# Zero rows of the expert-sorted token buffer `xs`: late per-expert padding replaced by a fill of the whole buffer during the first attention phase

A Trainium2 kernel in raw Bass, reviewed for correctness before it was run.

## The reference

~~~python
import numpy as np
import jax
import jax.numpy as jnp
def _softmax(x, axis=-1):
    return jax.nn.softmax(x, axis=axis)
def _gelu(x):
    return jax.nn.gelu(x, approximate=True)
def _silu(x):
    return jax.nn.silu(x)
def _sigmoid(x):
    return jax.nn.sigmoid(x)
def _layernorm(x, axis=-1, eps=1e-05):
    m = jnp.mean(x, axis=axis, keepdims=True)
    v = jnp.var(x, axis=axis, keepdims=True)
    return (x - m) / jnp.sqrt(v + eps)
def _scatter_add(tgt, idx, src, axis=0):
    return tgt.at[idx].add(src)
def _segment_sum(src, seg, n):
    return jax.ops.segment_sum(src, seg, n)
kernel_name = 'mk_seq_postln_d2_jaxref_r8_eef2ee'
def setup_inputs(seed: int=0):
    np.random.seed(seed)
    _w = jnp.asarray
    def _L0_attn_setup():
        import jax, jax.numpy as jnp
        import numpy as np
        DIM = 128
        HEADS = 16
        HEAD_DIM = 64
        WINDOW = 64
        key = jax.random.key(seed)
        ks = jax.random.split(key, 9)
        s = lambda fan_in: 1.0 / np.sqrt(fan_in)
        x = jax.random.normal(ks[0], (2, 256, DIM), dtype=jnp.float32)
        W1 = jax.random.uniform(ks[1], (DIM, DIM), jnp.float32, -s(DIM), s(DIM))
        b1 = jax.random.uniform(ks[2], (DIM,), jnp.float32, -s(DIM), s(DIM))
        W2 = jax.random.uniform(ks[3], (DIM, DIM), jnp.float32, -s(DIM), s(DIM))
        b2 = jax.random.uniform(ks[4], (DIM,), jnp.float32, -s(DIM), s(DIM))
        Wg = jax.random.uniform(ks[5], (3 * HEADS * HEAD_DIM, DIM), jnp.float32, -s(DIM), s(DIM))
        bg = jax.random.uniform(ks[6], (3 * HEADS * HEAD_DIM,), jnp.float32, -s(DIM), s(DIM))
        Wo = jax.random.uniform(ks[7], (DIM, HEADS * HEAD_DIM), jnp.float32, -s(HEADS * HEAD_DIM), s(HEADS * HEAD_DIM))
        bo = jax.random.uniform(ks[8], (DIM,), jnp.float32, -s(HEADS * HEAD_DIM), s(HEADS * HEAD_DIM))
        return {'x': x, 'W1': W1, 'b1': b1, 'W2': W2, 'b2': b2, 'Wg': Wg, 'bg': bg, 'Wo': Wo, 'bo': bo}
    _L0_attn_in = _L0_attn_setup()
    def _L0_ffn_setup():
        import jax, jax.numpy as jnp
        import numpy as np
        B, L, D = (4, 64, 128)
        E, TOP_K = (16, 4)
        F = 4 * D
        key = jax.random.key(seed)
        ks = jax.random.split(key, 6)
        scale = 0.02
        return {'x': jax.random.normal(ks[0], (B, L, D), jnp.float32), 'keys': jax.random.normal(ks[1], (E, D), jnp.float32), 'w1': jax.random.normal(ks[2], (E, F, D), jnp.float32) * scale, 'b1': jnp.zeros((E, F), jnp.float32), 'w2': jax.random.normal(ks[3], (E, D, F), jnp.float32) * scale, 'b2': jnp.zeros((E, D), jnp.float32), 'rw': jax.random.normal(ks[4], (E, D), jnp.float32) * scale, 'rb': jnp.zeros((E,), jnp.float32)}
    _L0_ffn_in = _L0_ffn_setup()
    def _L1_attn_setup():
        import jax, jax.numpy as jnp
        import numpy as np
        DIM = 128
        HEADS = 16
        HEAD_DIM = DIM // HEADS
        RANK = 16
        LORA_ALPHA = 1
        SCALING = LORA_ALPHA / RANK
        SCALE = HEAD_DIM ** (-0.5)
        B, N = (8, 128)
        def _lora_linear(x, W, A, Blo, bias=None):
            y = x @ W.T + x @ A.T @ Blo.T * SCALING
            if bias is not None:
                y = y + bias
            return y
        def _split_heads(t, b, n):
            return t.reshape(b, n, HEADS, HEAD_DIM).transpose(0, 2, 1, 3)
        key = jax.random.key(seed)
        ks = jax.random.split(key, 15)
        s = 1.0 / np.sqrt(DIM)
        inp = {'x': jax.random.normal(ks[0], (B, N, DIM), jnp.float32), 'Wq': jax.random.normal(ks[1], (DIM, DIM), jnp.float32) * s, 'Wk': jax.random.normal(ks[2], (DIM, DIM), jnp.float32) * s, 'Wv': jax.random.normal(ks[3], (DIM, DIM), jnp.float32) * s, 'Wo': jax.random.normal(ks[4], (DIM, DIM), jnp.float32) * s, 'bo': jnp.zeros((DIM,), jnp.float32), 'Aq': jax.random.normal(ks[5], (RANK, DIM), jnp.float32) * s, 'Bq': jax.random.normal(ks[6], (DIM, RANK), jnp.float32) * s, 'Ak': jax.random.normal(ks[7], (RANK, DIM), jnp.float32) * s, 'Bk': jax.random.normal(ks[8], (DIM, RANK), jnp.float32) * s, 'Av': jax.random.normal(ks[9], (RANK, DIM), jnp.float32) * s, 'Bv': jax.random.normal(ks[10], (DIM, RANK), jnp.float32) * s, 'Ao': jax.random.normal(ks[11], (RANK, DIM), jnp.float32) * s, 'Bo': jax.random.normal(ks[12], (DIM, RANK), jnp.float32) * s}
        return inp
    _L1_attn_in = _L1_attn_setup()
    def _L1_ffn_setup():
        import jax, jax.numpy as jnp
        import numpy as np
        from jax import lax
        T, B, I, M, O = (32, 64, 128, 128, 128)
        def _xavier(key, shape):
            fan_out, fan_in = shape
            limit = float(np.sqrt(6.0 / (fan_in + fan_out)))
            return jax.random.uniform(key, shape, jnp.float32, -limit, limit)
        key = jax.random.key(seed)
        ks = jax.random.split(key, 9)
        x = jax.random.normal(ks[0], (T, B, I), jnp.float32)
        return {'x': x, 'wf': _xavier(ks[1], (M, I)), 'uf': _xavier(ks[2], (M, M)), 'bf': jnp.zeros((M,), jnp.float32), 'wi': _xavier(ks[3], (M, I)), 'ui': _xavier(ks[4], (M, M)), 'bi': jnp.zeros((M,), jnp.float32), 'wc': _xavier(ks[5], (M, I)), 'uc': _xavier(ks[6], (M, M)), 'bc': jnp.zeros((M,), jnp.float32), 'wo': _xavier(ks[7], (O, I)), 'uo': _xavier(ks[8], (O, M)), 'bo': jnp.zeros((O,), jnp.float32), 'in_c': jnp.zeros((M,), jnp.float32)}
    _L1_ffn_in = _L1_ffn_setup()
    _d = {'L0_attn_x': _L0_attn_in['x'], 'L0_attn_W1': _L0_attn_in['W1'], 'L0_attn_b1': _L0_attn_in['b1'], 'L0_attn_W2': _L0_attn_in['W2'], 'L0_attn_b2': _L0_attn_in['b2'], 'L0_attn_Wg': _L0_attn_in['Wg'], 'L0_attn_bg': _L0_attn_in['bg'], 'L0_attn_Wo': _L0_attn_in['Wo'], 'L0_attn_bo': _L0_attn_in['bo'], 'L0_ffn_keys': _L0_ffn_in['keys'], 'L0_ffn_w1': _L0_ffn_in['w1'], 'L0_ffn_b1': _L0_ffn_in['b1'], 'L0_ffn_w2': _L0_ffn_in['w2'], 'L0_ffn_b2': _L0_ffn_in['b2'], 'L0_ffn_rw': _L0_ffn_in['rw'], 'L0_ffn_rb': _L0_ffn_in['rb'], 'L1_attn_Wq': _L1_attn_in['Wq'], 'L1_attn_Wk': _L1_attn_in['Wk'], 'L1_attn_Wv': _L1_attn_in['Wv'], 'L1_attn_Wo': _L1_attn_in['Wo'], 'L1_attn_bo': _L1_attn_in['bo'], 'L1_attn_Aq': _L1_attn_in['Aq'], 'L1_attn_Bq': _L1_attn_in['Bq'], 'L1_attn_Ak': _L1_attn_in['Ak'], 'L1_attn_Bk': _L1_attn_in['Bk'], 'L1_attn_Av': _L1_attn_in['Av'], 'L1_attn_Bv': _L1_attn_in['Bv'], 'L1_attn_Ao': _L1_attn_in['Ao'], 'L1_attn_Bo': _L1_attn_in['Bo'], 'L1_ffn_wf': _L1_ffn_in['wf'], 'L1_ffn_uf': _L1_ffn_in['uf'], 'L1_ffn_bf': _L1_ffn_in['bf'], 'L1_ffn_wi': _L1_ffn_in['wi'], 'L1_ffn_ui': _L1_ffn_in['ui'], 'L1_ffn_bi': _L1_ffn_in['bi'], 'L1_ffn_wc': _L1_ffn_in['wc'], 'L1_ffn_uc': _L1_ffn_in['uc'], 'L1_ffn_bc': _L1_ffn_in['bc'], 'L1_ffn_wo': _L1_ffn_in['wo'], 'L1_ffn_uo': _L1_ffn_in['uo'], 'L1_ffn_bo': _L1_ffn_in['bo'], 'L1_ffn_in_c': _L1_ffn_in['in_c']}
    _x0 = _d['L0_attn_x']
    _d['L0_attn_x'] = jax.random.normal(jax.random.fold_in(jax.random.key(seed), 1), (16, 256, 128), dtype=_x0.dtype)
    del _x0
    return _d
def reference(L0_attn_x, L0_attn_W1, L0_attn_b1, L0_attn_W2, L0_attn_b2, L0_attn_Wg, L0_attn_bg, L0_attn_Wo, L0_attn_bo, L0_ffn_keys, L0_ffn_w1, L0_ffn_b1, L0_ffn_w2, L0_ffn_b2, L0_ffn_rw, L0_ffn_rb, L1_attn_Wq, L1_attn_Wk, L1_attn_Wv, L1_attn_Wo, L1_attn_bo, L1_attn_Aq, L1_attn_Bq, L1_attn_Ak, L1_attn_Bk, L1_attn_Av, L1_attn_Bv, L1_attn_Ao, L1_attn_Bo, L1_ffn_wf, L1_ffn_uf, L1_ffn_bf, L1_ffn_wi, L1_ffn_ui, L1_ffn_bi, L1_ffn_wc, L1_ffn_uc, L1_ffn_bc, L1_ffn_wo, L1_ffn_uo, L1_ffn_bo, L1_ffn_in_c):
    def _L0_attn_ref(x, W1, b1, W2, b2, Wg, bg, Wo, bo):
        import jax, jax.numpy as jnp
        import numpy as np
        DIM = 128
        HEADS = 16
        HEAD_DIM = 64
        WINDOW = 64
        b, n, _ = x.shape
        h = jax.nn.silu(x @ W1.T + b1) @ W2.T + b2
        qkv = h @ Wg.T + bg
        q, k, v = jnp.split(qkv, 3, axis=-1)
        reshape = lambda t: t.reshape(b, n, HEADS, HEAD_DIM).transpose(0, 2, 1, 3)
        q, k, v = (reshape(q), reshape(k), reshape(v))
        dots = jnp.einsum('bhid,bhjd->bhij', q, k) * HEAD_DIM ** (-0.5)
        i = jnp.arange(n)[:, None]
        j = jnp.arange(n)[None, :]
        mask = j >= i + WINDOW
        dots = jnp.where(mask, -jnp.inf, dots)
        attn = jax.nn.softmax(dots, axis=-1)
        out = jnp.einsum('bhij,bhjd->bhid', attn, v)
        out = out.transpose(0, 2, 1, 3).reshape(b, n, HEADS * HEAD_DIM)
        return out @ Wo.T + bo
    def _L0_ffn_ref(x, keys, w1, b1, w2, b2, rw, rb):
        import jax, jax.numpy as jnp
        import numpy as np
        B, L, D = (4, 64, 128)
        E, TOP_K = (16, 4)
        F = 4 * D
        diff = x[:, :, None, :] - keys
        dist2 = jnp.sum(diff * diff, axis=-1)
        logits = -dist2 + jnp.einsum('bld,ed->ble', x, rw) + rb
        topv, topi = jax.lax.top_k(logits, TOP_K)
        w = jax.nn.softmax(topv, axis=-1)
        hidden = jax.nn.gelu(jnp.einsum('bld,efd->blef', x, w1) + b1, approximate=False)
        exp_out = jnp.einsum('blef,edf->bled', hidden, w2) + b2
        sel = jnp.take_along_axis(exp_out, topi[..., None], axis=2)
        fused = jnp.sum(w[..., None] * sel, axis=2)
        return fused
    def _L1_attn_ref(x, Wq, Wk, Wv, Wo, bo, Aq, Bq, Ak, Bk, Av, Bv, Ao, Bo):
        import jax, jax.numpy as jnp
        import numpy as np
        DIM = 128
        HEADS = 16
        HEAD_DIM = DIM // HEADS
        RANK = 16
        LORA_ALPHA = 1
        SCALING = LORA_ALPHA / RANK
        SCALE = HEAD_DIM ** (-0.5)
        B, N = (8, 128)
        def _lora_linear(x, W, A, Blo, bias=None):
            y = x @ W.T + x @ A.T @ Blo.T * SCALING
            if bias is not None:
                y = y + bias
            return y
        def _split_heads(t, b, n):
            return t.reshape(b, n, HEADS, HEAD_DIM).transpose(0, 2, 1, 3)
        b, n, c = x.shape
        q = _split_heads(_lora_linear(x, Wq, Aq, Bq), b, n)
        k = _split_heads(_lora_linear(x, Wk, Ak, Bk), b, n)
        v = _split_heads(_lora_linear(x, Wv, Av, Bv), b, n)
        attn = jnp.einsum('bhnd,bhmd->bhnm', q, k) * SCALE
        attn = jax.nn.softmax(attn, axis=-1)
        out = jnp.einsum('bhnm,bhmd->bhnd', attn, v)
        out = out.transpose(0, 2, 1, 3).reshape(b, n, c)
        return _lora_linear(out, Wo, Ao, Bo, bias=bo)
    def _L1_ffn_ref(x, wf, uf, bf, wi, ui, bi, wc, uc, bc, wo, uo, bo, in_c):
        import jax, jax.numpy as jnp
        import numpy as np
        from jax import lax
        T, B, I, M, O = (32, 64, 128, 128, 128)
        def _xavier(key, shape):
            fan_out, fan_in = shape
            limit = float(np.sqrt(6.0 / (fan_in + fan_out)))
            return jax.random.uniform(key, shape, jnp.float32, -limit, limit)
        batch = x.shape[1]
        c0 = jnp.broadcast_to(in_c, (batch, in_c.shape[0]))
        def step(c, xt):
            ft = jax.nn.sigmoid(xt @ wf.T + c @ uf.T + bf)
            it = jax.nn.sigmoid(xt @ wi.T + c @ ui.T + bi)
            gt = jnp.tanh(xt @ wc.T + c @ uc.T + bc)
            c = ft * c + it * gt
            return (c, None)
        c_final, _ = lax.scan(step, c0, x)
        h = jnp.tanh(jnp.einsum('tbi,oi->tbo', x, wo) + c_final @ uo.T + bo)
        return h
    x = L0_attn_x
    x = _layernorm(x + _L0_attn_ref(x, L0_attn_W1, L0_attn_b1, L0_attn_W2, L0_attn_b2, L0_attn_Wg, L0_attn_bg, L0_attn_Wo, L0_attn_bo), axis=-1)
    x = _layernorm(x + _L0_ffn_ref(x, L0_ffn_keys, L0_ffn_w1, L0_ffn_b1, L0_ffn_w2, L0_ffn_b2, L0_ffn_rw, L0_ffn_rb), axis=-1)
    x = _layernorm(x + _L1_attn_ref(x, L1_attn_Wq, L1_attn_Wk, L1_attn_Wv, L1_attn_Wo, L1_attn_bo, L1_attn_Aq, L1_attn_Bq, L1_attn_Ak, L1_attn_Bk, L1_attn_Av, L1_attn_Bv, L1_attn_Ao, L1_attn_Bo), axis=-1)
    x = _layernorm(x + _L1_ffn_ref(x, L1_ffn_wf, L1_ffn_uf, L1_ffn_bf, L1_ffn_wi, L1_ffn_ui, L1_ffn_bi, L1_ffn_wc, L1_ffn_uc, L1_ffn_bc, L1_ffn_wo, L1_ffn_uo, L1_ffn_bo, L1_ffn_in_c), axis=-1)
    return x
_drawn_inputs = setup_inputs
def setup_inputs(seed=0):
    import zlib
    import numpy as np
    out = dict(_drawn_inputs(seed))
    spreads = {'L0_ffn_b1': (0.0, 0.304),
     'L0_ffn_b2': (0.0, 0.1),
     'L0_ffn_rb': (0.0, 0.8),
     'L1_attn_bo': (0.0, 0.1),
     'L1_ffn_bf': (0.0, 0.756),
     'L1_ffn_bi': (0.0, 0.672),
     'L1_ffn_bc': (0.0, 0.1),
     'L1_ffn_bo': (0.0, 0.1),
     'L1_ffn_in_c': (0.0, 0.8)}
    factors = {'L0_attn_W1': 8.0,
     'L0_attn_b1': 7.587,
     'L0_ffn_rw': 8.0,
     'L1_attn_Aq': 8.0,
     'L1_attn_Bq': 8.0,
     'L1_attn_Ak': 8.0,
     'L1_attn_Bk': 8.0,
     'L1_attn_Av': 8.0,
     'L1_attn_Bv': 8.0,
     'L1_attn_Ao': 8.0,
     'L1_attn_Bo': 8.0}
    for name, (base, spread) in spreads.items():
        noise = np.random.default_rng([zlib.crc32(name.encode()), seed]).standard_normal(out[name].shape)
        drawn = base * np.exp(spread * noise) if base else spread * noise
        out[name] = jnp.asarray(drawn.astype(out[name].dtype))
    for name, factor in factors.items():
        out[name] = (out[name] * factor).astype(out[name].dtype)
    return out
~~~

## The kernel before

This version passed the check below.

Parts that the change does not touch are left out, as marked.

~~~python
import concourse.bass as bass
from concourse import mybir
from contextlib import ExitStack
DT = mybir.dt
fp32, bf16, i32, u32 = DT.float32, DT.bfloat16, DT.int32, DT.uint32
ACT = mybir.ActivationFunctionType
ALU = mybir.AluOpType
B, N, D = 16, 256, 128
TOK = B * N
TT = N // 128
H, DH = 16, 64
PAIRS = H // 2
WINDOW = 64
SCALE0 = DH ** -0.5
E, TOPK, F = 16, 4, 512
FC = F // 128
H1, DH1 = 16, 8
SCALE1 = DH1 ** -0.5
RANK, LORA = 16, 1.0 / 16
NPART = 3
MROW = 64
NMAX = NPART * H // 2
BIG = 1.0e30
EPS = 1e-5
GT = 128
CAP = TOK + GT
DUMMY = E * CAP
NT = (TOK * TOPK + E * (GT - 1)) // GT
NT += -NT % 4
ROWS = DUMMY + GT
WA = F + FC
WB = FC * D + D
WCOLS = WA + WB
def batch_loop(eng, front, end, back, body):
    for b in range(front):
        body(b)
    with eng.Fori(front, end) as b:
        body(b)
    for b in range(end, end + back):
        body(b)
class Tally:
    FULL = 3
    def __init__(self, offsets):
        self.offsets = offsets
    def before(self, b, k=0):
# ... lines 46 to 49 left out
        return sum(t for c, n, t in takes_place if (c, n) < (b, k))
def attention_loop(eng, body):
    for b in range(-3, 3):
        body(b, b % 3)
    with eng.Fori(0, 3) as i:
        for k in range(3):
            body(3 * i + (3 + k), k)
# ... lines 57 to 74 left out
def build(nc, t, out):
    ctx = ExitStack()
    with ctx:
        def sb(name, shape, dt=fp32, c=ctx):
            return c.enter_context(nc.sbuf_tensor(name, shape, dt))
        def sem(name):
            return ctx.enter_context(nc.semaphore(name))
        psum = ctx.enter_context(nc.psum_tensor("psum", [128, 8 * 512], fp32))
        bank = [psum[:, i * 512:(i + 1) * 512] for i in range(8)]
        ident = sb("ident", [128, 128])
        x_all = sb("x_all", [128, B * TT, D])
        wall = sb("wall", [128, E, WCOLS])
        posf_all = sb("posf_all", [128, B * TT * TOPK])
        pos_all = sb("pos_all", [128, B * TT * TOPK], u32)
        gate_all = sb("gate_all", [128, B, TT * TOPK])
        count = sb("count", [128, E])
        first_row = sb("first_row", [128, E])
        cnt_i = sb("cnt_i", [128, E], i32)
        ntile = sb("ntile", [128, E])
        ncum = sb("ncum", [128, E])
        delta = sb("delta", [128, E])
        tile_no = sb("tile_no", [128, 2])
        past = sb("past", [128, E])
        skip = sb("skip", [128, E])
        ended = sb("ended", [128, 2, E])
        before_e = sb("before_e", [128, 2, E])
        tile_e = sb("tile_e", [128, 2])
        tile_s = sb("tile_s", [128, 2])
        used = sb("used", [128, 2])
        plan2 = sb("plan2", [128, 2, 2], i32)
        pad_at = sb("pad_at", [128, E], i32)
        plan = sb("plan", [1, 512], i32)
        zrow = sb("zrow", [128, D])
        minus_half = sb("minus_half", [128, 8])
        a = ExitStack()
        wg = sb("wg", [128, 3 * H * DH], c=a)
        wo = sb("wo", [128, PAIRS, D], c=a)
        w1 = sb("w1", [128, D], c=a)
        w2 = sb("w2", [128, D], c=a)
        cols = sb("cols", [128, 3 + 2 * PAIRS], c=a)
        bv = sb("bv", [128, H * DH], c=a)
        hT = sb("hT", [128, TOK], c=a)
        h1 = sb("h1", [128, 2, 512], c=a)
        hV = sb("hV", [128, N], c=a)
        qT = sb("qT", [128, PAIRS, N], c=a)
        kT = sb("kT", [128, PAIRS, N], c=a)
        V = sb("V", [128, TT, H * DH], c=a)
        band = sb("band", [128, TT, N], c=a)
        shifted = sb("shifted", [128, 2, TT, 2, N], c=a)
        least = sb("least", [128, 2, 4], c=a)
        P = sb("P", [128, 2, TT, 2, N], c=a)
        rowsum = sb("rowsum", [128, 2, 4], c=a)
        rinv = sb("rinv", [128, 2, 4], c=a)
        PT = sb("PT", [128, 2, 2, 2 * N], c=a)
        OT = sb("OT", [128, 2, N], c=a)
# ... lines 130 to 186 left out
        xg = sb("xg", [128, 4, D], c=e2)
        xgT = sb("xgT", [128, 4, GT], c=e2)
        wA = sb("wA", [128, 4, WA], c=e2)
        wB = sb("wB", [128, 4, WB], c=e2)
        hid = sb("hid", [128, 4, FC, GT], c=e2)
        yrow = sb("yrow", [128, 4, D], c=e2)
        e2.close()
# ... lines 194 to 215 left out
        st2 = sb("st2", [128, 8, 6])
        mv2 = sb("mv2", [128, 4, 8, 2])
        rstd2 = sb("rstd2", [128, 4, 8])
        nh2 = sb("nh2", [128, 4, 8])
        ve2 = sb("ve2", [128, 4, 8])
        shift2 = sb("shift2", [128, 4, 8])
        u2 = sb("u2", [128, 8])
        UP = [psum[:, 0:1024], psum[:, 1024:2048]]
        TI, DN = [bank[4], bank[7]], [bank[5], bank[6]]
        S0, S1, PTA, PTB, OTB, J, Y, M = bank
        xs = nc.dram_tensor("xs", (ROWS, D), fp32, kind="Internal").ap()
        ys = nc.dram_tensor("ys", (NT * GT, D), fp32, kind="Internal").ap()
        qkd = nc.dram_tensor("qkd", (2, NPART, 128, N), bf16, kind="Internal").ap()
        plan_d = nc.dram_tensor("plan_d", (128, 4), i32, kind="Internal").ap()
        names = """w_in xT_in0 xT_in1 xT_in2 xT_in3 wg_in rest_in x_in wall_in cst cst2 went_on hA_mm hA_act hB_mm h_ready
            qk_mm q_ev k_ev v_mm v_ev hv_ready
            scores shifted_ready exps rinv_ready pn_ready pn1_ready pt_mm ptA_ev ptB_ev pv_mm ot_ev wo_mm yT_ev
            m_y var_ready pow_ready x1c_ready m_x x1T_ready m_l mask_ready m_r pos_ready xsq_ready x1_kept scat exp_w top_ready
            ksq_ready rmat_ready a_done plan_ready zrow_ready plan_out plan_in pad_in
            b2_mm xg_in0 xg_in1 xg_in2 xg_in3 tin_mm xgT_ready wA_ready wB_ready up_mm hid_ready dn_mm yrow_ready ys_out
            cw_in lora_mm c_set cleared st_full exps1 s_full max_done pv_full o_free full0 full1 free0 free1 a1_ready parts_ready
            qkd_out stk rows_clear nm_ready x2_ready x2_kept x3_ready x3_kept gate_act scan_done
            yk_in comb_done var2_ready pow2_ready posc_ready state_mm state_ready h_pre h_pre_last last_sum var3_ready pow3_ready scale_ready h_act fin_ready out_done""".split()
        s = {n: sem(n) for n in names}
        def pair(b, p, off=0):
            return 8 * b + (p + off)
        def is_pair(b, p, off):
            return 0 <= 8 * b + p + off < 8 * B if isinstance(b, int) else True
        def is_batch(b, off):
            return 0 <= b + off < B if isinstance(b, int) else True
        def need(eng, name, n):
            if not isinstance(n, int) or n > 0:
                eng.wait_ge(s[name], n)
        def need_alone(eng, name, n):
            if not isinstance(n, int) or n > 0:
                eng.wait_ge(s[name], n)
                eng.sem_inc(s["went_on"], 1)
        GROUPS = B // 4
        def group(c):
            return [x[:, 8 * c:8 * c + 8, :].rearrange("q (k i) d -> q k i d", i=TT) for x in (xo_all, x_all)]
        def per_batch(v):
            return v[:, :, :].rearrange("q (o i) d -> q o i d", o=1).to_broadcast([128, 4, TT, D])
        def has(b, off):
            return 0 <= b + off < B if isinstance(b, int) else True
        PRODUCTS = [(0, 0), (0, 1), (0, 2), (1, 0), (1, 1), (2, 0)]
        NSTK = len(PRODUCTS) + NPART
        TO3, TMB, QK, TOT, VP, TO0, WO = (1, 0), (0, 0), (0, 1), (1, 1), (0, 2), (1, 2), (0, 3)
        GB, TMA, TO1, TX, GA, TO2 = (1, 3), (1, 4), (0, 5), (1, 5), (0, 4), (0, 6)
        tally = [Tally([(0,), (2,), (1,), (-1,), (-2,), (0,), (0,)]), Tally([(-1,), (-1,), (0,), (-2,), (1,), (3, -1)])]
        TOS = [TO3, TO0, TO1, TO2]
        ST = psum[:, 0:1024]
        SB = [bank[2], bank[3], bank[4]]
        OB, MIS = bank[5], [bank[6], bank[7]]
        def shared(use):
            return MIS[use[0]]
        def need_full(eng, b, use):
            need(eng, f"full{use[0]}", tally[use[0]].before(b, use[1] + 1))
        def need_free(eng, b, use, done=0):
            need(eng, f"free{use[0]}", tally[use[0]].before(b, use[1] + done))
        def quad(b, p):
            return (-1, 3) if p < 2 else (0, p // 2 - 1)
        def is_tile(i, p, off):
            return 0 <= 4 * i + p + off < NT if isinstance(i, int) else True
        def pad(eng, e):
            at = eng.value_load(pad_at[0:1, e:e + 1], min_val=0, max_val=DUMMY) if e < E else DUMMY
            eng.dma_start(xs[bass.ds(at, GT), :], zrow[:, :]).then_inc(s["pad_in"], 16)
        block = ctx.enter_context(nc.Block())
        NCH = TOK // 512
        @block.sync
        def _(sp):
            def load(dst, src, signal):
                dst = dst[:, :, :] if len(dst.shape) == 3 else dst[:, :]
                sp.dma_start(dst, t[src]).then_inc(s[signal], 16)
            for dst, src in ((w1, "w1T"), (w2, "w2T"), (cols, "colsA")):
                load(dst, src, "w_in")
            for c in range(4):
                sp.dma_start(hT[:, c * (TOK // 4):(c + 1) * (TOK // 4)], t["xT"][:, c * (TOK // 4):(c + 1) * (TOK // 4)]).then_inc(s[f"xT_in{c}"], 16)
            load(wg, "wgT", "wg_in")
            for dst, src in ((ident, "ident"), (bv, "bvB"), (keysT, "keysT"), (rwT, "rwT"), (rconst, "rbB"), (wo, "woT")):
                load(dst, src, "rest_in")
            sp.dma_start(x_all[:, :, :], t["x"].rearrange("(n p) d -> p n d", p=128)).then_inc(s["x_in"], 16)
            load(wall[:, :, 0:WA + FC * D + 1], "wall", "wall_in")
            sp.wait_ge(s["plan_ready"], 1)
            sp.dma_start(plan_d, plan2[:, :, :].rearrange("q k c -> q (k c)")).then_inc(s["plan_out"], 16)
            sp.wait_ge(s["zrow_ready"], 1)
            for e in range(3):
                pad(sp, e)
            sp.wait_ge(s["plan_out"], 16)
            sp.dma_start(plan[:, :], plan_d.rearrange("(o t) c -> o (t c)", o=1)).then_inc(s["plan_in"], 16)
            for e in range(3, E // 2):
                pad(sp, e)
            sp.wait_ge(s["plan_in"], 16)
            sp.wait_ge(s["pad_in"], 16 * (E + 1))
            sp.wait_ge(s["a_done"], 4)
            def row_of(n):
                at = 2 * n + 1
                src = plan[0:1, at:at + 1] if isinstance(n, int) else plan[0:1, bass.ds(at, 1)]
                return sp.value_load(src, min_val=0, max_val=DUMMY)
            def load_rows(n, buf):
                need_alone(sp, "tin_mm", n - 3)
                sp.dma_start(xg[:, buf, :], xs[bass.ds(row_of(n), GT), :]).then_inc(s[f"xg_in{buf}"], 16)
            def store_rows(n, buf):
                need_alone(sp, "yrow_ready", n + 2)
                need_alone(sp, "ys_out", 8 * n)
                sp.dma_start(ys[bass.ds(n * GT, 2 * GT), :].rearrange("(a p) d -> p a d", a=2), yrow[:, buf:buf + 2, :]).then_inc(s["ys_out"], 16)
            for n in range(4):
                load_rows(n, n)
            def body(i):
                for p in range(4):
                    n = 4 * i + p
                    if is_tile(i, p, 4):
# ... lines 327 to 335 left out
            def attention(b, par):
                if has(b, 2):
                    load = (par + 2) % 3
                    need_alone(sp, "parts_ready", b + 3)
                    need_alone(sp, "stk", 16 * NSTK * (b + 2))
                    for w in range(2):
                        sp.dma_start(qkd[w].rearrange("a r n -> r a n"), parts[:, :, w * N:(w + 1) * N]).then_inc(s["qkd_out"], 16)
                    need_alone(sp, "qkd_out", 32 * (b + 3))
                    need_alone(sp, "st_full", 8 * b)
                    rows = qkd.rearrange("w a (d h) n -> w (a d) h n", h=H1)
                    n = 0
                    for qa in range(NPART):
                        count = NPART - qa
                        sp.dma_start(kst[load][DH1 * n:DH1 * (n + count), :, :], rows[1, 0:DH1 * count, :, :]).then_inc(s["stk"], 16)
                        for k in range(count):
                            sp.dma_start(qst[load][DH1 * (n + k):DH1 * (n + k + 1), :, :], rows[0, DH1 * qa:DH1 * (qa + 1), :, :]).then_inc(s["stk"], 16)
                        n += count
            sp.wait_ge(s["cleared"], 2)
            attention_loop(sp, attention)
# ... lines 355 to 359 left out
        def _(pool):
            g = nc.gpsimd
            g.memset(P[:, :, :, :, :], 0.0).then_inc(s["cst2"], 1)
            g.memset(band[:, :, :], 0.0).then_inc(s["cst"], 1)
            pool.wait_ge(s["cst"], 1)
            for it in range(TT):
                g.affine_select(out=band[:, it, :], in_=band[:, it, :], compare_op=ALU.is_ge, fill=-BIG,
                                base=WINDOW - 1 + 128 * it, pattern=[[-1, N]], channel_multiplier=1).then_inc(s["cst"], 1)
            g.memset(ones[:, :], 1.0).then_inc(s["cst"], 1)
            g.memset(onesb[:, :], 1.0).then_inc(s["cst"], 1)
            pool.wait_ge(s["cst"], 5)
            g.affine_select(out=tri[:, :], in_=onesb[:, :], compare_op=ALU.is_gt, fill=0.0, base=0,
                            pattern=[[1, 128]], channel_multiplier=-1).then_inc(s["cst"], 1)
            g.iota(iota_e[:, :], pattern=[[1, E]], base=0, channel_multiplier=0,
                   allow_small_or_imprecise_dtypes=True).then_inc(s["cst"], 1)
            g.iota(first_row[:, :], pattern=[[CAP // 16, E]], base=0, channel_multiplier=0,
                   allow_small_or_imprecise_dtypes=True).then_inc(s["cst"], 1)
            g.memset(count[:, :], 0.0).then_inc(s["cst"], 1)
            g.memset(minus_half[:, :], -0.5)
            g.drain()
            g.memset(zrow[:, :], 0.0).then_inc(s["zrow_ready"], 1)
            g.iota(tile_no[:, :], pattern=[[1, 2]], base=0, channel_multiplier=2,
                   allow_small_or_imprecise_dtypes=True).then_inc(s["zrow_ready"], 1)
            pool.wait_ge(s["h_ready"], 1)
            g.tensor_copy(hV[:, :], hT[:, 0:N]).then_inc(s["hv_ready"], 1)
            def body(b):
                for p in range(8):
                    if p == 5 and is_batch(b, 1):
                        need(pool, "v_mm", 4 * b + 4)
                        g.tensor_copy(hV[:, :], hT[:, bass.ds((b + 1) * N, N)]).then_inc(s["hv_ready"], 1)
                    if p == 4 and is_batch(b, -1):
                        need_alone(pool, "var_ready", b)
                        g.tensor_tensor(rstd[:, :], veps[:, :], minus_half[:, 0:TT], ALU.pow).then_inc(s["pow_ready"], 1)
                    if p == 5 and is_batch(b, -1):
                        need(pool, "x1c_ready", b)
                        g.tensor_copy(x_all[:, bass.ds((b - 1) * TT, TT), :], x1c[:, :, :]).then_inc(s["x1_kept"], 1)
                    if p < 4 and is_batch(b, -2):
                        if p == 0:
                            need_alone(pool, "pos_ready", b - 1)
                        for k in (2 * p, 2 * p + 1):
                            nc.gpsimd.indirect_dma_start(
                                out=xs, out_offset=bass.IndirectOffsetOnAxis(pos[:, k:k + 1], 0),
                                in_=x1c[:, k // TOPK, :], in_offset=None).then_inc(s["scat"], 16)
                    if is_pair(b, p, 0):
                        par = p % 2
                        for h in range(2):
                            need_alone(pool, "rinv_ready", 2 * pair(b, p) + (h + 1))
                            for it in range(TT - h):
                                n = 2 * h + it
                                x = P[:, par, it, h, 0:(N - WINDOW if it == 0 else N)]
                                g.tensor_scalar(x, x, rinv[:, par, n:n + 1], None, ALU.mult).then_inc(s["pn_ready"], 1)
            batch_loop(pool, 2, B - 1, 3, body)
            pool.wait_ge(s["scat"], 16 * B * TT * TOPK)
            g.drain().then_inc(s["a_done"], 1)
            pool.wait_ge(s["a_done"], 4)
            def clear(k):
                g.drain()
                g.memset(qst[k][:, :, :].rearrange("q h n -> q (h n)").bitcast(fp32), 0.0)
                g.memset(kst[k][:, :, :].rearrange("q h n -> q (h n)").bitcast(fp32), 0.0)
            def select_rows():
                rows = kst[0][MROW:MROW + NMAX, :, :]
                g.drain()
                for half in range(2):
                    r = rows[:, half * H1 // 2:(half + 1) * H1 // 2, :]
                    for k in range(NPART):
                        g.affine_select(out=r, in_=r, compare_op=ALU.not_equal, fill=1.0, base=-k * H1 // 2,
# ... lines 426 to 431 left out
            npos = B * TT * TOPK
            pool.wait_ge(s["plan_ready"], 3)
            at = posf_all[:, :].rearrange("q (n o) -> q n o", o=1)
            g.tensor_tensor(shift[:, :, :], shift[:, :, :], delta[:, :].rearrange("q (o e) -> q o e", o=1).to_broadcast([128, npos, E]), ALU.mult)
            g.drain()
            w = E // 2
            while w:
                g.tensor_tensor(shift[:, :, 0:w], shift[:, :, 0:w], shift[:, :, w:2 * w], ALU.add)
                g.drain()
                w //= 2
            g.tensor_tensor(at, at, shift[:, :, 0:1], ALU.add)
            g.drain()
            g.tensor_copy(pos_all[:, :], posf_all[:, :])
# ... lines 445 to 452 left out
            g.memset(v32[:, :, :, :, DH1:DH1 + 1], 1.0).then_inc(s["cleared"], 1)
            pool.wait_ge(s["wB_ready"], NT)
            clear(2)
            select_copy(2)
            g.drain().then_inc(s["cleared"], 1)
            pool.wait_ge(s["ys_out"], 8 * NT)
            def fetch(b):
                if has(b, 4):
                    g.tensor_copy(posc[:, :], pos_all[:, bass.ds((b + 4) * TT * TOPK, TT * TOPK)]).then_inc(s["posc_ready"], 1)
                    need_alone(pool, "posc_ready", b + 5)
                    need_alone(pool, "comb_done", b + 4)
                    for n in range(TT * TOPK):
                        g.indirect_dma_start(out=yk[:, n, :], out_offset=None, in_=ys,
                                             in_offset=bass.IndirectOffsetOnAxis(posc[:, n:n + 1], 0)).then_inc(s["yk_in"], 16)
            def keep(b):
                if has(b, 3) or has(b, -1):
# ... lines 469 to 471 left out
                if has(b, -1):
                    need(pool, "x3_ready", b)
                    g.tensor_copy(x_all[:, bass.ds((b - 1) * TT, TT), :], x3c[:, :, :]).then_inc(s["x3_kept"], 1)
                if has(b, 3):
                    need_alone(pool, "x2_ready", b + 4)
                    g.tensor_tensor(x_all[:, bass.ds((b + 3) * TT, TT), :], x2c[:, :, :],
                                    bo1[:, :].rearrange("q (o d) -> q o d", o=1).to_broadcast([128, TT, D]), ALU.add).then_inc(s["x2_kept"], 1)
            def weigh(b):
                if has(b, 4):
# ... lines 481 to 489 left out
                    g.drain()
                    g.tensor_tensor(acc, acc, x_all[:, bass.ds((b + 4) * TT, TT), :], ALU.add).then_inc(s["comb_done"], 1)
            def clear_rows(b, slot):
                if has(b, 2):
# ... lines 494 to 510 left out
            xo, xt = group(GROUPS - 1)
            pool.wait_ge(s["state_ready"], 1)
            g.tensor_tensor(xo, xo, per_batch(state), ALU.add).then_inc(s["h_pre_last"], 1)
            for c in range(GROUPS):
                if c == 1:
                    pool.wait_ge(s["h_act"], GROUPS)
                    g.tensor_tensor(xt, xt, xo, ALU.add).then_inc(s["last_sum"], 1)
                pool.wait_ge(s["var3_ready"], c + 1)
                g.tensor_tensor(rstd2[:, c, :], ve2[:, c, :], minus_half[:, :], ALU.pow).then_inc(s["pow3_ready"], 1)
        @block.tensor
        def _(pe):
# ... lines 522 to 552 left out
            pe.wait_ge(s["cst"], 5)
            pe.wait_ge(s["rmat_ready"], 1)
            mm(M[:, 0:E], ones[:, :], ksq[:, :], start=True, stop=True).then_inc(s["ksq_ready"], 1)
            pe.wait_ge(s["rest_in"], 96)
            pe.wait_ge(s["hv_ready"], 1)
            pe.wait_ge(s["rmat_ready"], 2)
            for jt in range(TT):
                vproj(jt, 0, jt)
            def body(b):
                for p in range(8):
# ... lines 563 to 579 left out
                    if p % 2 == 0 and is_pair(b, p, -4):
                        need(pe, "ot_ev", pair(b, p, -2))
                        for k in range(2):
                            r = (p - 4 + k) % 8
                            if r == 0:
                                need(pe, "yT_ev", b)
                            mm(Y[:, 0:N], wo[:, r, :], OT[:, k, :], start=(r == 0), stop=(r == 7)).then_inc(s["wo_mm"], 1)
                    if p == 0 and has(b, 0) and has(b, -1):
                        need(pe, "pos_ready", b - 1)
# ... lines 589 to 654 left out
            for e in range(E):
                b2 = wall[:, e, WA + FC * D:WA + FC * D + 1].to_broadcast([128, D])
                mm(psum[:, e * D:(e + 1) * D], b2, ident[:, :], start=True, stop=True).then_inc(s["b2_mm"], 1)
            pe.drain().then_inc(s["a_done"], 1)
            pe.wait_ge(s["a_done"], 4)
            def rows_in(n, buf, loads):
                need(pe, f"xg_in{buf}", loads)
                need(pe, "xgT_ready", n - 1)
                nc.tensor.transpose(TI[buf % 2][:, 0:GT], xg[:, buf, :], ident[:, :]).then_inc(s["tin_mm"], 1)
            rows_in(0, 0, 16)
            rows_in(1, 1, 16)
            def tiles(i):
# ... lines 667 to 672 left out
                for p in range(4):
                    n, two = 4 * i + p, p % 2
                    if is_tile(i, p, 0):
# ... lines 676 to 678 left out
                        for f in range(FC):
                            at = (f // 2) * 512 + (f % 2) * GT
                            mm(UP[two][:, at:at + GT], wA[:, p, f * 128:(f + 1) * 128], xgT[:, p, :], start=True, stop=True).then_inc(s["up_mm"], 1)
                    if isinstance(i, int) and i == 1 and p == 1:
                        pe.wait_ge(s["c_set"], 1)
# ... lines 684 to 805 left out
        def _(act):
            sc = nc.scalar
            act.wait_ge(s["w_in"], 48)
            def qk_evac(b, p, n):
                r = (p + 7) % 8
                need(act, "qk_mm", n + 1)
                sc.activation(qT[:, r, :], J[:, 0:N], ACT.Identity, bias=cols[:, 3 + r:4 + r]).then_inc(s["q_ev"], 1)
                sc.activation(kT[:, r, :], J[:, N:2 * N], ACT.Identity, bias=cols[:, 3 + PAIRS + r:4 + PAIRS + r]).then_inc(s["k_ev"], 1)
            for c in range(NCH + 1):
                if c < NCH:
# ... lines 816 to 826 left out
            def body(b):
                for p in range(8):
# ... lines 829 to 852 left out
                                last = sc.activation(P[:, par, it, h, 0:w], shifted[:, par, it, h, 0:w], ACT.Exp, scale=-1.0,
                                                     bias=least[:, par, n:n + 1], accum_out=rowsum[:, par, n:n + 1])
                            last.then_inc(s["exps"], 1)
                    if is_pair(b, p, 7):
                        qk_evac(b, p, pair(b, p, 7))
                    if p == 5 and is_batch(b, -1):
                        for it in range(TT):
                            sc.activation(sqj[:, :], x1c[:, it, :], ACT.Square, accum_out=xsq[:, it:it + 1]).then_inc(s["xsq_ready"], 1)
                            need(act, "xsq_ready", 2 * b - 1 + it)
                    if p == 2 and is_batch(b, -1):
                        need(act, "wo_mm", 8 * b)
                        need(act, "m_y", b - 1)
                        sc.activation(yT[:, :], Y[:, 0:N], ACT.Identity, bias=cols[:, 2:3]).then_inc(s["yT_ev"], 1)
            batch_loop(act, 2, B - 1, 2, body)
            for k in range(0, E, 4):
                act.wait_ge(s["b2_mm"], k + 4)
                sc.copy(wall[:, k:k + 4, WA + FC * D:WCOLS], psum[:, k * D:(k + 4) * D].rearrange("q (e d) -> q e d", e=4))
            act.drain().then_inc(s["a_done"], 1)
            act.wait_ge(s["plan_ready"], 1)
            act.wait_ge(s["zrow_ready"], 1)
            for e in range(E // 2, E + 1):
                pad(act, e)
            act.wait_ge(s["a_done"], 4)
            def tiles(i):
                for p in range(4):
                    n, two = 4 * i + p, p % 2
                    if is_tile(i, p, 0):
                        need(act, "dn_mm", n - 3)
                        for f in range(FC):
                            at = (f // 2) * 512 + (f % 2) * GT
                            need(act, "up_mm", 4 * n + (2 * (f // 2) + 2))
                            sc.activation(hid[:, p, f, :], UP[two][:, at:at + GT], ACT.Gelu, bias=wA[:, p, F + f:F + f + 1]).then_inc(s["hid_ready"], 1)
            batch_loop(act, 2, NT // 4 - 1, 2, tiles)
            def attention(b, par):
                for p in range(8):
                    off, j = quad(b, p)
                    if has(b, 0):
                        need(act, "st_full", 8 * b + p + 1)
                        need(act, "pv_full", 4 * b + (p // 2 - 1))
                        sc.activation(pc[:, p % 4, :, :, :].rearrange("q h j n -> q (h j n)"), ST, ACT.Exp, scale=SCALE1).then_inc(s["exps1"], 1)
# ... lines 893 to 917 left out
                    if p == 4 and has(b, -2):
                        need_full(act, b, GB)
                        sc.activation(tg[:, :], shared(GB)[:, 0:N], ACT.Tanh, bias=gcol[:, 2:3]).then_inc(s["gate_act"], 1)
                        sc.activation(xo_all[:, bass.ds((b - 2) * TT, TT), :].rearrange("q i d -> q (i d)"), shared(GB)[:, N:2 * N], ACT.Copy).then_inc(s["free1"], 1)
                    if p == 5 and has(b, 1):
                        maxima_row(b, TMA, (par + 1) % 3, 0)
# ... lines 924 to 930 left out
            def maxima_row(b, use, slot, half):
                need_full(act, b, use)
                hh = H1 // 2
                sc.activation(qst[slot][MROW:MROW + NMAX, half * hh:half * hh + hh, :],
                              shared(use).bitcast(bf16)[0:NMAX, 0:N].rearrange("q (o n) -> q o n", o=1).to_broadcast([NMAX, hh, N]),
                              ACT.Copy).then_inc(s[f"free{use[0]}"], 1)
            attention_loop(act, attention)
# ... lines 938 to 950 left out
        def _(dve):
# ... lines 952 to 956 left out
            dve.wait_ge(s["cst"], 9)
            v.tensor_scalar(first_row[:, :], first_row[:, :], 16.0, None, ALU.mult).then_inc(s["rmat_ready"], 1)
            dve.wait_ge(s["ksq_ready"], 1)
            v.tensor_tensor(rconst[:, :], rconst[:, :], M[:, 0:E], ALU.subtract).then_inc(s["rmat_ready"], 1)
            v.drain()
            for jt in range(TT):
# ... lines 963 to 968 left out
            def body(b):
                for p in range(8):
# ... lines 971 to 1033 left out
                    if p == 3:
                        need(dve, "m_y", b)
                        need(dve, "xsq_ready", 2 * b - 2)
                        v.tensor_tensor(res[:, :, :], M[:, 0:N].rearrange("q (i d) -> q i d", i=TT), x_all[:, bass.ds((b - 1) * TT, TT), :], ALU.add)
                        v.drain()
                        moments(v, res, TT, st, mv, nhalf[:, :], veps[:, :]).then_inc(s["var_ready"], 1)
# ... lines 1040 to 1047 left out
                    if p == 7:
# ... lines 1049 to 1051 left out
                        for it in range(TT):
                            v.tensor_tensor(junk[:, it * TOPK:(it + 1) * TOPK, :], hot[:, it, :, :],
                                            rank[:, it:it + 1, :].to_broadcast([128, TOPK, E]), ALU.mult)
                        v.drain()
                        v.tensor_reduce(out=posf[:, :], in_=junk[:, :, :], axis=mybir.AxisListType.X, op=ALU.add)
                        for it in range(TT):
                            v.tensor_scalar(gate_all[:, bass.ds(b - 1, 1), it * TOPK:(it + 1) * TOPK].rearrange("q o k -> q (o k)"), wexp[:, it, :], wsum[:, it:it + 1], None, ALU.mult)
                        v.drain()
                        v.tensor_copy(posf_all[:, bass.ds((b - 1) * TT * TOPK, TT * TOPK)], posf[:, :])
                        v.tensor_copy(pos[:, :], posf[:, :]).then_inc(s["pos_ready"], 1)
            dve.wait_ge(s["x_in"], 16)
            batch_loop(dve, 2, B - 1, 2, body)
            v.drain().then_inc(s["a_done"], 1)
            dve.wait_ge(s["zrow_ready"], 2)
            v.tensor_scalar(past[:, :], count[:, :], float(GT - 1), None, ALU.add)
            v.drain()
            v.tensor_copy(cnt_i[:, :], past[:, :])
            v.drain()
            v.tensor_scalar(cnt_i[:, :], cnt_i[:, :], GT.bit_length() - 1, None, ALU.logical_shift_right)
            v.drain()
            v.tensor_copy(ntile[:, :], cnt_i[:, :])
# ... lines 1073 to 1077 left out
                v.tensor_scalar(ended[:, k, :], ncum[:, :], tile_no[:, k:k + 1], None, ALU.is_le)
            v.drain()
            v.tensor_reduce(out=tile_e[:, :], in_=ended[:, :, :], axis=mybir.AxisListType.X, op=ALU.add)
            v.tensor_tensor(before_e[:, :, :], ended[:, :, :], ntile[:, :].rearrange("q (o e) -> q o e", o=1).to_broadcast([128, 2, E]), ALU.mult)
            v.drain()
            v.tensor_reduce(out=tile_s[:, :], in_=before_e[:, :, :], axis=mybir.AxisListType.X, op=ALU.add)
            v.tensor_scalar(used[:, :], tile_e[:, :], float(E), None, ALU.is_lt)
            v.drain()
            v.tensor_tensor(tile_s[:, :], tile_no[:, :], tile_s[:, :], ALU.subtract)
            v.drain()
            v.tensor_scalar(tile_s[:, :], tile_s[:, :], float(GT), float(-DUMMY), ALU.mult, ALU.add)
            v.drain()
            v.scalar_tensor_tensor(tile_s[:, :], tile_e[:, :], float(CAP), tile_s[:, :], ALU.mult, ALU.add)
            v.tensor_scalar(plan2[:, :, 0], tile_e[:, :], float(E - 1), None, ALU.min)
            v.drain()
            v.tensor_tensor(tile_s[:, :], tile_s[:, :], used[:, :], ALU.mult)
            v.drain()
            v.tensor_scalar(plan2[:, :, 1], tile_s[:, :], float(DUMMY), None, ALU.add)
            v.tensor_tensor(skip[:, :], count[:, :], first_row[:, :], ALU.add)
            v.drain()
            v.tensor_copy(pad_at[:, :], skip[:, :])
            v.drain().then_inc(s["plan_ready"], 1)
            v.tensor_tensor(past[:, :], ncum[:, :], ntile[:, :], ALU.subtract)
            v.drain()
            v.scalar_tensor_tensor(past[:, :], past[:, :], float(GT), first_row[:, :], ALU.mult, ALU.subtract)
            v.drain()
            v.tensor_copy(delta[:, 0:1], past[:, 0:1])
            v.tensor_tensor(delta[:, 1:E], past[:, 1:E], past[:, 0:E - 1], ALU.subtract).then_inc(s["plan_ready"], 1)
            dve.wait_ge(s["wall_in"], 16)
            dve.wait_ge(s["a_done"], 4)
            dve.wait_ge(s["plan_in"], 16)
            def expert_of(n):
                src = plan[0:1, 2 * n:2 * n + 1] if isinstance(n, int) else plan[0:1, bass.ds(2 * n, 1)]
                return dve.value_load(src, min_val=0, max_val=E - 1)
            def weights_A(e, par):
                v.tensor_copy(wA[:, par, :], wall[:, bass.ds(e, 1), 0:WA].rearrange("q o c -> q (o c)")).then_inc(s["wA_ready"], 1)
            def weights_B(e, par):
                v.tensor_copy(wB[:, par, :], wall[:, bass.ds(e, 1), WA:WCOLS].rearrange("q o c -> q (o c)")).then_inc(s["wB_ready"], 1)
            def rows_T(n, buf):
                need(dve, "tin_mm", n + 1)
                v.tensor_copy(xgT[:, buf, :], TI[buf % 2][:, 0:GT]).then_inc(s["xgT_ready"], 1)
            for n in range(2):
                first = expert_of(n)
# ... lines 1121 to 1131 left out
            def prepare():
# ... lines 1133 to 1138 left out
                npos = B * TT * TOPK
                v.tensor_tensor(shift[:, :, :], posf_all[:, :].rearrange("q (n o) -> q n o", o=1).to_broadcast([128, npos, E]),
                                first_row[:, :].rearrange("q (o e) -> q o e", o=1).to_broadcast([128, npos, E]), ALU.is_ge).then_inc(s["plan_ready"], 1)
            def tiles(i):
                for p in range(4):
# ... lines 1144 to 1191 left out
            def norms_start(b):
                if has(b, 3):
                    need(dve, "comb_done", b + 4)
                if has(b, -1):
                    need_full(dve, b, WO)
                    need(dve, "x2_kept", b)
                    v.tensor_tensor(res2, shared(WO)[:, 0:N].rearrange("q (i d) -> q i d", i=TT), x_all[:, bass.ds((b - 1) * TT, TT), :], ALU.add).then_inc(s["free0"], 1)
                    v.drain()
                x, outs = norm_tiles(b)
# ... lines 1201 to 1311 left out
def kernel(**inputs):
# ... lines 1313 to 1317 left out
    t = {k[3:]: nc.dram_tensor(k, v.shape, my.dt.float32, kind="ExternalInput").ap() for k, v in arrays.items()}
    out = nc.dram_tensor("out", (TOK, D), my.dt.float32, kind="ExternalOutput").ap()
# ... lines 1320 to 1323 left out
~~~

## The change

The expert phase reads `xs` in tiles of 128 rows, so the unused tail of each expert's region must hold zeros. Instead of computing each expert's end and padding there after routing, the sync queue now clears all of `xs` while the first attention layer runs, one 128-row slab of all sixteen experts per DMA. The fills are paced by `wo_mm`, and the scatter of each batch waits until the slabs it can reach have been cleared. This takes sixteen register loads, seventeen late DMAs and a few vector instructions out of the transition between the phases.

~~~diff
--- before.py
+++ after.py
@@ -94,16 +94,14 @@
         ncum = sb("ncum", [128, E])
         delta = sb("delta", [128, E])
         tile_no = sb("tile_no", [128, 2])
         past = sb("past", [128, E])
-        skip = sb("skip", [128, E])
         ended = sb("ended", [128, 2, E])
         before_e = sb("before_e", [128, 2, E])
         tile_e = sb("tile_e", [128, 2])
         tile_s = sb("tile_s", [128, 2])
         used = sb("used", [128, 2])
         plan2 = sb("plan2", [128, 2, 2], i32)
-        pad_at = sb("pad_at", [128, E], i32)
         plan = sb("plan", [1, 512], i32)
         zrow = sb("zrow", [128, D])
         minus_half = sb("minus_half", [128, 8])
         a = ExitStack()
@@ -230,9 +228,9 @@
         names = """w_in xT_in0 xT_in1 xT_in2 xT_in3 wg_in rest_in x_in wall_in cst cst2 went_on hA_mm hA_act hB_mm h_ready
             qk_mm q_ev k_ev v_mm v_ev hv_ready
             scores shifted_ready exps rinv_ready pn_ready pn1_ready pt_mm ptA_ev ptB_ev pv_mm ot_ev wo_mm yT_ev
             m_y var_ready pow_ready x1c_ready m_x x1T_ready m_l mask_ready m_r pos_ready xsq_ready x1_kept scat exp_w top_ready
-            ksq_ready rmat_ready a_done plan_ready zrow_ready plan_out plan_in pad_in
+            ksq_ready rmat_ready a_done plan_ready zrow_ready plan_out plan_in filled
             b2_mm xg_in0 xg_in1 xg_in2 xg_in3 tin_mm xgT_ready wA_ready wB_ready up_mm hid_ready dn_mm yrow_ready ys_out
             cw_in lora_mm c_set cleared st_full exps1 s_full max_done pv_full o_free full0 full1 free0 free1 a1_ready parts_ready
             qkd_out stk rows_clear nm_ready x2_ready x2_kept x3_ready x3_kept gate_act scan_done
             yk_in comb_done var2_ready pow2_ready posc_ready state_mm state_ready h_pre h_pre_last last_sum var3_ready pow3_ready scale_ready h_act fin_ready out_done""".split()
@@ -275,11 +273,8 @@
         def quad(b, p):
             return (-1, 3) if p < 2 else (0, p // 2 - 1)
         def is_tile(i, p, off):
             return 0 <= 4 * i + p + off < NT if isinstance(i, int) else True
-        def pad(eng, e):
-            at = eng.value_load(pad_at[0:1, e:e + 1], min_val=0, max_val=DUMMY) if e < E else DUMMY
-            eng.dma_start(xs[bass.ds(at, GT), :], zrow[:, :]).then_inc(s["pad_in"], 16)
         block = ctx.enter_context(nc.Block())
         NCH = TOK // 512
         @block.sync
         def _(sp):
@@ -294,19 +289,22 @@
             for dst, src in ((ident, "ident"), (bv, "bvB"), (keysT, "keysT"), (rwT, "rwT"), (rconst, "rbB"), (wo, "woT")):
                 load(dst, src, "rest_in")
             sp.dma_start(x_all[:, :, :], t["x"].rearrange("(n p) d -> p n d", p=128)).then_inc(s["x_in"], 16)
             load(wall[:, :, 0:WA + FC * D + 1], "wall", "wall_in")
+            sp.wait_ge(s["zrow_ready"], 1)
+            rows = xs[0:DUMMY, :].rearrange("(e r) d -> r e d", e=E)
+            nothing = zrow[:, :].rearrange("q (o d) -> q o d", o=1).to_broadcast([128, E, D])
+            for c in range(CAP // 128):
+                if c >= 4:
+                    sp.wait_ge(s["wo_mm"], PAIRS * (c // 2 - 1))
+                sp.dma_start(rows[128 * c:128 * c + 128, :, :], nothing).then_inc(s["filled"], 16)
+            sp.dma_start(xs[DUMMY:ROWS, :], zrow[:, :]).then_inc(s["filled"], 16)
             sp.wait_ge(s["plan_ready"], 1)
             sp.dma_start(plan_d, plan2[:, :, :].rearrange("q k c -> q (k c)")).then_inc(s["plan_out"], 16)
-            sp.wait_ge(s["zrow_ready"], 1)
-            for e in range(3):
-                pad(sp, e)
             sp.wait_ge(s["plan_out"], 16)
             sp.dma_start(plan[:, :], plan_d.rearrange("(o t) c -> o (t c)", o=1)).then_inc(s["plan_in"], 16)
-            for e in range(3, E // 2):
-                pad(sp, e)
             sp.wait_ge(s["plan_in"], 16)
-            sp.wait_ge(s["pad_in"], 16 * (E + 1))
+            sp.wait_ge(s["filled"], 16 * (CAP // 128 + 1))
             sp.wait_ge(s["a_done"], 4)
             def row_of(n):
                 at = 2 * n + 1
                 src = plan[0:1, at:at + 1] if isinstance(n, int) else plan[0:1, bass.ds(at, 1)]
@@ -395,8 +393,9 @@
                         g.tensor_copy(x_all[:, bass.ds((b - 1) * TT, TT), :], x1c[:, :, :]).then_inc(s["x1_kept"], 1)
                     if p < 4 and is_batch(b, -2):
                         if p == 0:
                             need_alone(pool, "pos_ready", b - 1)
+                            need_alone(pool, "filled", 32 * (b - 1))
                         for k in (2 * p, 2 * p + 1):
                             nc.gpsimd.indirect_dma_start(
                                 out=xs, out_offset=bass.IndirectOffsetOnAxis(pos[:, k:k + 1], 0),
                                 in_=x1c[:, k // TOPK, :], in_offset=None).then_inc(s["scat"], 16)
@@ -867,12 +866,8 @@
             for k in range(0, E, 4):
                 act.wait_ge(s["b2_mm"], k + 4)
                 sc.copy(wall[:, k:k + 4, WA + FC * D:WCOLS], psum[:, k * D:(k + 4) * D].rearrange("q (e d) -> q e d", e=4))
             act.drain().then_inc(s["a_done"], 1)
-            act.wait_ge(s["plan_ready"], 1)
-            act.wait_ge(s["zrow_ready"], 1)
-            for e in range(E // 2, E + 1):
-                pad(act, e)
             act.wait_ge(s["a_done"], 4)
             def tiles(i):
                 for p in range(4):
                     n, two = 4 * i + p, p % 2
@@ -1092,11 +1087,8 @@
             v.drain()
             v.tensor_tensor(tile_s[:, :], tile_s[:, :], used[:, :], ALU.mult)
             v.drain()
             v.tensor_scalar(plan2[:, :, 1], tile_s[:, :], float(DUMMY), None, ALU.add)
-            v.tensor_tensor(skip[:, :], count[:, :], first_row[:, :], ALU.add)
-            v.drain()
-            v.tensor_copy(pad_at[:, :], skip[:, :])
             v.drain().then_inc(s["plan_ready"], 1)
             v.tensor_tensor(past[:, :], ncum[:, :], ntile[:, :], ALU.subtract)
             v.drain()
             v.scalar_tensor_tensor(past[:, :], past[:, :], float(GT), first_row[:, :], ALU.mult, ALU.subtract)
~~~

## The check

The check is the build for the chip, then a run in the instruction-level simulator with its race detector on. The run must end, and the outputs must be finite and agree with the reference within bounds. The ways it can end:

A. it passes
B. a data race: two accesses to the same memory (SBUF, PSUM or DRAM) that nothing orders, a PSUM bank conflict among them
C. a semaphore race: a wait that different increments can meet, or an increment or clear that is not ordered with a wait and can change what the wait sees
D. deadlock or hang: instructions wait on each other for ever, whether the build finds the cycle, the simulator stops, or the run times out
E. NaN or inf turns up in an output or on the way
F. wrong values: finite, but they differ from the reference by more than the check allows
G. a read of memory that was never written or still holds another tile's data, or an access out of bounds
H. the build refuses the kernel: no space, an operand or instruction that the hardware rules do not allow, or a check of the builder such as low-precision accumulation
I. the chip stops the program with an error

## The review, before the run

**Size of the fill.** `CAP` is 4096 + 128 = 4224, so `CAP // 128` is 33 slabs. `rows` has shape [4224, 16, 128], and each slice [128, 16, 128] matches `nothing`, a stride-0 source, which a DMA may have. `DUMMY:ROWS` is 128 rows and gets its own DMA. The total on `filled` is 16 × 34 = 544, which equals the final wait `16 * (CAP // 128 + 1)`. Every row that a tile can load is therefore written. Safe.

**Which slabs a scatter can reach.** Trip `b` scatters batch `b-2`. By then an expert holds at most 256·(b-1) rows, which is slabs 0 to 2(b-1)-1. Their increments sum to 32·(b-1), the value in `need_alone(pool, "filled", 32 * (b - 1))`. For b = 2 it is 32, and for b = 17 it is 512. As arithmetic the count is right.

**Whether the count names those slabs.** It does so only if the fills complete in issue order. Slabs 0 to 3 are issued back to back with no wait. Slabs 4 and 5 follow at `wo_mm` ≥ 8, and batch 0's scatter cannot come before that point, since its residual needs the same products. So up to six DMAs on one semaphore can be outstanding when Pool waits for 32.

Each DMA adds its 16 in parts from independent engines. Slabs 2 and 3 can supply the 32 as far as any wait in the kernel orders the fills, and parts of six slabs can while slab 0 is still being written. The Trainium skill's page "DMA: Bandwidth & Descriptors" describes this case: when two transfers in flight share a semaphore, a threshold meant for the earlier one can be met by early completions of the later one. It also says that one issuing engine's DMAs do not complete in FIFO order.

The same holds on later trips. At wait 32·(b-1), slabs 2(b-1) and up may already be issued. Slab 2b-2 needs only `wo_mm` ≥ 8·(b-2), while the scatter's own inputs imply 8·(b-1). The `wo_mm` pacing limits when a fill starts, and nothing makes one fill wait for a given earlier one to complete.

The consequence is a late zero row landing on a scattered token row. The untouched code avoids this pattern: `xT_in0..3` and `xg_in0..3` are separate semaphores, `store_rows` waits for `ys_out` ≥ 8·n before each further store, and `stk` and `qkd_out` are waited in full before more is issued. This wait deserves the least trust.

**Fill against scatter addresses.** With ordered completion the rows are disjoint. The earlier version ran register-addressed pads beside scatters that could still be in flight and passed, so exact addresses seem to be compared.

**Deadlock.** The last slab needed on trip `b` is 2b-3, which waits for `wo_mm` ≥ 8·(b-3). That is earlier than what the scatter's own data needs. Slab 32 waits for 120 of 128. The sync queue has no other phase-one work behind these waits, because its loads come first. Safe.

**`zrow_ready`.** The memset of `zrow` gives the first increment and the iota on the same engine gives the second. Waiting for 1 resembles the existing partial waits on `cst`. Safe.

**Removed code.** `skip`, `pad_at` and `pad` have no remaining use in the visible lines. `plan2` still has a drain before `plan_ready`. ScalarE no longer waits for `plan_ready`, but its expert work still follows `a_done` and `up_mm`. Safe.

**Descriptors and space.** One slab is 2048 runs of 512 bytes over 16 engines, far below 65,535 each. SBUF use shrinks. Numerics are unchanged if the order holds.

Chances: A 0.19, B 0.14, C 0.59, D 0.02, E 0.01, F 0.02, G 0.01, H 0.02, I 0.00.

Forecast: C

## The result

The version failed with a semaphore race.

~~~text
SemaphoreRace: Pool (I-897) waits for semaphore $157 filled >= 32, which can be met by SP (I-69) (incremented it to 16), SP (I-70) (incremented it to 32) and also by SP (I-74) (incremented it to 80), SP (I-76) (incremented it to 96): on hardware the wait may pass after either.
~~~

## The repair

A later version passed the same check. Against the failing version:

~~~diff
--- before.py
+++ after.py
@@ -288,18 +288,20 @@
             load(wg, "wgT", "wg_in")
             for dst, src in ((ident, "ident"), (bv, "bvB"), (keysT, "keysT"), (rwT, "rwT"), (rconst, "rbB"), (wo, "woT")):
                 load(dst, src, "rest_in")
             sp.dma_start(x_all[:, :, :], t["x"].rearrange("(n p) d -> p n d", p=128)).then_inc(s["x_in"], 16)
             load(wall[:, :, 0:WA + FC * D + 1], "wall", "wall_in")
             sp.wait_ge(s["zrow_ready"], 1)
             rows = xs[0:DUMMY, :].rearrange("(e r) d -> r e d", e=E)
             nothing = zrow[:, :].rearrange("q (o d) -> q o d", o=1).to_broadcast([128, E, D])
             for c in range(CAP // 128):
+                if c % 2 == 0 and c > 0:
+                    sp.wait_ge(s["filled"], 16 * c)
                 if c >= 4:
                     sp.wait_ge(s["wo_mm"], PAIRS * (c // 2 - 1))
                 sp.dma_start(rows[128 * c:128 * c + 128, :, :], nothing).then_inc(s["filled"], 16)
             sp.dma_start(xs[DUMMY:ROWS, :], zrow[:, :]).then_inc(s["filled"], 16)
             sp.wait_ge(s["plan_ready"], 1)
             sp.dma_start(plan_d, plan2[:, :, :].rearrange("q k c -> q (k c)")).then_inc(s["plan_out"], 16)
             sp.wait_ge(s["plan_out"], 16)
             sp.dma_start(plan[:, :], plan_d.rearrange("(o t) c -> o (t c)", o=1)).then_inc(s["plan_in"], 16)
             sp.wait_ge(s["plan_in"], 16)
~~~

## Why

The fault lies between one semaphore's producers and its reader on Pool, which counts on a partial sum. The sync queue issues 33 slab fills, each with

`sp.dma_start(rows[128 * c:128 * c + 128, :, :], nothing).then_inc(s["filled"], 16)`

and Pool gates each batch's scatter with

`need_alone(pool, "filled", 32 * (b - 1))`.

The threshold is meant to say that slabs 0 to 2(b-1)-1 are complete. It is only a sum, so it says that only if later slabs cannot contribute before the earlier ones finish. In the failing version nothing enforces this. Slabs 0 to 3 have no wait between them, and from c = 4 the only wait is `sp.wait_ge(s["wo_mm"], PAIRS * (c // 2 - 1))`. For slabs 4 and 5 that wait depends on the tensor engine's progress, not on earlier fills.

The message can be counted out. `filled >= 32` is trip b = 2, the first trip whose `is_batch(b, -2)` scatter exists. I-69 raises the semaphore to 16 and I-70 to 32, so they are slabs 0 and 1. I-71 and I-72 are then slabs 2 and 3. From c = 4 each fill has a wait before it, so I-73 is a wait and I-74 is slab 4, whose increment is 16 × 5 = 80. I-75 is a wait and I-76 is slab 5, 16 × 6 = 96.

Both of those waits ask for `wo_mm` ≥ 8, which batch 0's own products supply before its scatter. Slabs 4 and 5 can therefore be in flight beside slabs 0 and 1 when Pool waits. By the message either pair can supply 32, so the wait does not identify slabs 0 and 1.

The repair adds

`if c % 2 == 0 and c > 0:`
`sp.wait_ge(s["filled"], 16 * c)`

before each even slab. When slab c is about to be issued, exactly c fills have been issued, and their whole sum is 16c. The wait therefore passes only when every one of them has landed. At c = 2 the value is 32, so slabs 2 onward cannot start until slabs 0 and 1 are complete, and only those two can meet Pool's first wait.

In general Pool's value 32·(b-1) is 16c for c = 2(b-1), the threshold that holds back slab 2(b-1) itself. At b = 17 it is 512, matched by the wait at c = 32. Two fills may still overlap within a pair, but Pool waits only at pair boundaries, so their order does not matter. The final `sp.wait_ge(s["filled"], 16 * (CAP // 128 + 1))` asks for 544, the sum of all 34 fills, and was never ambiguous.

This cures the ordering and does not merely silence the checker: after it, the count really implies which rows are zero. The two added lines are the whole repair. The `wo_mm` pacing, the removal of `pad`, `pad_at` and `skip`, and Pool's own wait are unchanged between the failing and the passing version.

The evidence does not settle why the message names slabs 4 and 5 and not slabs 2 and 3, which have even less between them and slabs 0 and 1. Only trip 2 is reported; later trips have the same form, but no message for them was shown. The time the added waits cost on the sync queue is not shown.

## On a chip

It could do harm on a chip. The Trainium skill's page "DMA: Bandwidth & Descriptors" states that one queue's transfers need not complete in order and that two in flight on one semaphore can meet a threshold early, so a late zero fill could overwrite token rows already scattered into `xs`, giving wrong values with no error. How likely slabs 0 or 1 are to be that late is not shown; nothing was run on a chip.

## The review in hindsight

The review was right. The deciding step was to check the count first and then ask a separate question under "Whether the count names those slabs". It listed which fills could be outstanding when Pool waits for 32, and found slabs 4 and 5 released at `wo_mm` ≥ 8, before batch 0's scatter. Those are the two fills that the message names as the alternative. Comparing with `store_rows`, which waits for `ys_out` before each further store, also pointed at the missing line; the repair has the same form.

One example goes beyond the evidence: "Slabs 2 and 3 can supply the 32" rests on the missing wait between the fills, but the message does not list those two. The remark that exact addresses "seem to be compared" rests on the earlier version passing and stays an inference. Neither affects the forecast.

## What to carry to other kernels

When a wait on a shared DMA semaphore is meant to prove that particular transfers are done, list every transfer that may already be issued at that moment. If a later one can add to the same count before the earlier ones finish, the threshold names nobody, however exact the arithmetic. Pacing the issue by another engine's progress does not order completions when that progress does not itself depend on the earlier transfers. Make the issuer wait for the full sum of what it has issued before it starts a transfer beyond the reader's threshold, and place those waits at the values the reader uses.
